# A change to a kernel

A Trainium2 kernel in raw Bass. Each change is traced through the code before it is run; then its result is given, and at the end why.

## The inputs

From the reference program:

~~~python
kernel_name = 'mk_xattn_seq_d1_seqx_r2_e61799'
_drawn_inputs = setup_inputs
def setup_inputs(seed: int=0):
    np.random.seed(seed)
    _w = jnp.asarray
    def _rec_inputs():
        import jax
        import jax.numpy as jnp
        _rk = jax.random.key(seed)
        x = -0.0003482 + 1 * jax.random.normal(jax.random.fold_in(_rk, 1), (2, 2048, 576), jnp.float32)
        _lenS = 2048 - jax.random.randint(jax.random.fold_in(_rk, 7), (2,), 0, max(1, 2048 // 4) + 1, jnp.int32)
        _lenS2 = 128 - jax.random.randint(jax.random.fold_in(_rk, 8), (2,), 0, max(1, 128 // 4) + 1, jnp.int32)
        _ctx_1152P = jax.random.normal(jax.random.fold_in(_rk, 11), (2, 16, 576), jnp.float32)
        _ctx_1152c = jax.random.dirichlet(jax.random.fold_in(_rk, 511), 0.3 * jnp.ones((16,), jnp.float32), (2, 128))
        _ctx_1152t = jnp.einsum('bsk,bkd->bsd', _ctx_1152c, _ctx_1152P)
        _ctx_1152t = _ctx_1152t * jax.lax.rsqrt(jnp.mean(jnp.square(_ctx_1152t)) + 1e-12) * 0.953939
        ctx_1152 = -0.000348611 + 1.00001 * (_ctx_1152t + 0.3 * jax.random.normal(jax.random.fold_in(_rk, 611), (2, 128, 576), jnp.float32))
        return (x, ctx_1152)
    x, ctx_1152 = _rec_inputs()
    def _L0_xattn_setup():
        import jax, jax.numpy as jnp
        import numpy as np
        HEADS = 16
        NUM_VIP = 136
        VIP_SCALE = 1.0
        def _heads(x, h):
            b, s, d = x.shape
            return x.reshape(b, s, h, d // h).transpose(0, 2, 1, 3)
        def _sdpa(q, k, v):
            scale = 1.0 / jnp.sqrt(jnp.asarray(q.shape[-1], q.dtype))
            scores = jnp.einsum('bhqd,bhkd->bhqk', q, k) * scale
            attn = jax.nn.softmax(scores, axis=-1)
            return jnp.einsum('bhqk,bhkd->bhqd', attn, v)
        key = jax.random.key(seed)
        ks = jax.random.split(key, 9)
        d = 576
        w = 0.02
        return {'hidden_states': jax.random.normal(ks[0], (2, 4096, d), jnp.float32), 'encoder_hidden_states': jax.random.normal(ks[1], (2, 286, d), jnp.float32), 'Wq': jax.random.normal(ks[2], (d, d), jnp.float32) * w, 'Wk': jax.random.normal(ks[3], (d, d), jnp.float32) * w, 'Wv': jax.random.normal(ks[4], (d, d), jnp.float32) * w, 'Wo': jax.random.normal(ks[5], (d, d), jnp.float32) * w, 'Wk_vip': jax.random.normal(ks[6], (d, d), jnp.float32) * w, 'Wv_vip': jax.random.normal(ks[7], (d, d), jnp.float32) * w, 'Wo_vip': jax.random.normal(ks[8], (d, d), jnp.float32) * w}
    _L0_xattn_all = _L0_xattn_setup()
    _L0_xattn_in = {k: v for k, v in _L0_xattn_all.items() if k in ('Wq', 'Wk', 'Wv', 'Wo', 'Wk_vip', 'Wv_vip', 'Wo_vip')}
    del _L0_xattn_all
    return {'x': x, 'ctx_1152': ctx_1152, 'L0_xattn_Wq': _L0_xattn_in['Wq'], 'L0_xattn_Wk': _L0_xattn_in['Wk'], 'L0_xattn_Wv': _L0_xattn_in['Wv'], 'L0_xattn_Wo': _L0_xattn_in['Wo'], 'L0_xattn_Wk_vip': _L0_xattn_in['Wk_vip'], 'L0_xattn_Wv_vip': _L0_xattn_in['Wv_vip'], 'L0_xattn_Wo_vip': _L0_xattn_in['Wo_vip']}
def setup_inputs(seed=0):
    import zlib
    import numpy as np
    out = dict(_drawn_inputs(seed))
    spreads = {}
    factors = {'L0_xattn_Wq': 3.091, 'L0_xattn_Wk': 5.936, 'L0_xattn_Wk_vip': 3.674}
    for name, (base, spread) in spreads.items():
        noise = np.random.default_rng([zlib.crc32(name.encode()), seed]).standard_normal(out[name].shape)
        drawn = base * np.exp(spread * noise) if base else spread * noise
        out[name] = jnp.asarray(drawn.astype(out[name].dtype))
    for name, factor in factors.items():
        out[name] = (out[name] * factor).astype(out[name].dtype)
    return out
~~~

## The kernel

This version passes the check below. Parts that the changes do not touch are left out, as marked.

~~~python
from contextlib import ExitStack
import numpy as np
import concourse.bass as bass
from concourse import mybir
F32 = mybir.dt.float32
F32R = mybir.dt.float32r
ALU = mybir.AluOpType
ACT = mybir.ActivationFunctionType
AX = mybir.AxisListType
NUM_VIP = 136
HEADS = 16
P = 128
TOK = 256
BLK = TOK // P
BATCHES = 2
PARTS = 3
CHUNKS = 5
SHARED = 4
VCOLS = 64
def channel_order(head_dim):
    order, sizes = [], []
    for c in range(CHUNKS):
# ... lines 23 to 28 left out
def output_order(head_dim):
    main = [head_dim * h + d for h in range(HEADS) for d in range(32)]
    return main + [head_dim * h + d for h in range(HEADS) for d in range(32, head_dim)]
def build(nc, dram, out):
    D = dram["wq"].shape[0]
    S = dram["x"].shape[1]
    HD = D // HEADS
    KEYS = dram["ctx"].shape[1] // BATCHES
    ENC = (KEYS - NUM_VIP) % KEYS
    VIP = KEYS - ENC
    STEPS = S // TOK
    FULL = D // P
    REST = D - FULL * P
    KC = FULL + 1
    HALF = D // 2
    SCALE = float(HD) ** -0.5
    _, SIZES = channel_order(HD)
    STARTS = [sum(SIZES[:c]) for c in range(CHUNKS)]
    WIDE = max(SIZES)
    LASTR = HD // SHARED
    QROWS = 3 * HD + 4
    MAXROW = 3 * HD
    TAIL = HD - 32
    ONB = HEADS * 32
    VIPCOL = ONB + 2 * HEADS * TAIL
    ONW = VIPCOL + HEADS * VIP
    PAIRS = HEADS // 2
    RING = 3
    assert REST == 64 == HEADS * TAIL and ONW == 6 * P and KEYS == P and HEADS * VIP == P
    assert HD + VIP + 2 <= VCOLS and QROWS <= P and sum(SIZES) == D
    def words(ap):
        return ap.bitcast(F32)
    with ExitStack() as ctx:
        def sem(name):
            return ctx.enter_context(nc.semaphore(name))
        def sb(name, shape, dt=F32, stack=ctx):
            return stack.enter_context(nc.sbuf_tensor(name, shape, dt))
        wq_hi = sb("wq_hi", [P, KC, D], F32R)
        wq_lo = sb("wq_lo", [P, KC, D], F32R)
        wo_hi = sb("wo_hi", [P, KC, D], F32R)
        wo_lo = sb("wo_lo", [P, KC, D], F32R)
        vw_hi = sb("vw_hi", [P, BATCHES, D], F32R)
        vw_lo = sb("vw_lo", [P, BATCHES, D], F32R)
        k_diag = sb("k_diag", [WIDE, BATCHES, CHUNKS, PARTS, KEYS], F32R)
        k_pack = sb("k_pack", [QROWS, HEADS, BATCHES, KEYS], F32R)
# ... lines 74 to 77 left out
        x_lo = sb("x_lo", [P, FULL, TOK], F32R)
        q_hi = sb("q_hi", [WIDE, CHUNKS, TOK], F32R)
        q_lo = sb("q_lo", [WIDE, CHUNKS, TOK], F32R)
        q_pack = sb("q_pack", [QROWS, BATCHES, HEADS, TOK], F32R)
        neg_max = sb("neg_max", [P, BLK, 2, HEADS])
        nm_hi = sb("nm_hi", [2 * HEADS, TOK], F32R)
        nm_lo = sb("nm_lo", [2 * HEADS, TOK], F32R)
        r_sums = sb("r_sums", [P, BLK, HEADS, 2])
        with ExitStack() as early:
            def st(name, shape, dt=F32):
                return sb(name, shape, dt, early)
            vv_diag = st("vv_diag", [P, BATCHES, KC, HEADS, VIP])
            raw_a = st("raw_a", [P, KC, D])
            raw_b = st("raw_b", [P, KC, D])
            ctx_t = st("ctx_t", [P, KC, BATCHES, KEYS])
            k_raw = st("k_raw", [WIDE, CHUNKS, BATCHES, KEYS])
            vv_t = st("vv_t", [P, KC, BATCHES, VIP])
            mask_part = st("mask_part", [P, PARTS])
            mask_head = st("mask_head", [P, KC, HEADS])
            marks_raw = st("marks_raw", [4, KEYS])
            marks = st("marks", [4, KEYS], F32R)
            v_const = st("v_const", [KEYS, VCOLS - HD])
            raw_c = st("raw_c", [P, KC, D])
        probs = sb("probs", [P, RING, 2, TOK])
        o_norm = sb("o_norm", [P, BLK, ONW])
        ot_hi = sb("ot_hi", [P, BLK, 6, P], F32R)
        ot_lo = sb("ot_lo", [P, BLK, 6, P], F32R)
        resid = sb("resid", [P, BLK, D])
        y = sb("y", [P, BLK, D])
        (ld_ctx, ld_wk, ld_wkv, ld_wv, ld_wvv, ld_wov, ld_wo, ld_wq, ld_small, vext_zero, vext_const, k_ps, kraw_rdy,
         khi_rdy, klo_rdy, marks_rdy, kpacked, kdiag_rdy, kraw_zero, v_ps, v_rdy, vv_ps, vv_rdy, diag_rdy, vw_ps, vwhi_rdy,
         vwlo_rdy, wqhi_rdy, wqlo_rdy, wohi_rdy, wolo_rdy) = (
            sem(n) for n in ("ld_ctx", "ld_wk", "ld_wkv", "ld_wv", "ld_wvv", "ld_wov", "ld_wo", "ld_wq", "ld_small",
                             "vext_zero", "vext_const", "k_ps", "kraw_rdy", "khi_rdy", "klo_rdy", "marks_rdy",
                             "kpacked", "kdiag_rdy", "kraw_zero", "v_ps", "v_rdy", "vv_ps", "vv_rdy", "diag_rdy", "vw_ps",
                             "vwhi_rdy", "vwlo_rdy", "wqhi_rdy", "wqlo_rdy", "wohi_rdy", "wolo_rdy"))
        x_in = [sem(f"x_in{b}") for b in range(BATCHES)]
        packed = [sem(f"packed{b}") for b in range(BATCHES)]
# ... lines 116 to 121 left out
        def ps(name, shape):
            return ctx.enter_context(nc.psum_tensor(name, shape, F32))
        s_bank = [ps(f"s_bank{i}", [P, 2, TOK]) for i in range(2)]
        v_bank = [ps(f"v_bank{t}", [P, PAIRS, VCOLS]) for t in range(BLK)]
        q_bank = [ps(f"q_bank{i}", [P, 512]) for i in range(2)]
        o_bank = [ps(f"o_bank{i}", [P, 512]) for i in range(2)]
        v_flat = [bank[:].rearrange("p h n -> p (h n)") for bank in v_bank]
        s_flat = [bank[:].rearrange("p a n -> p (a n)") for bank in s_bank]
        value_bank = [o_bank[0][:], o_bank[1][:], s_flat[0], s_flat[1]]
        vw_bank = [o_bank[0][:], o_bank[1][:], v_flat[0], v_flat[1]]
        block = ctx.enter_context(nc.Block())
        def size(kk):
            return P if kk < FULL else REST
        SMALLS = 5
        KPACKS = 3 * (PARTS + 1) + 1
        PACKS = 3 * (PARTS + 1)
        MAXES = 4
        JOBS = CHUNKS * BLK
# ... lines 140 to 142 left out
        def reach(eng, s, count):
            if not (isinstance(count, int) and count <= 0):
                eng.wait_ge(s, count)
        def steps(eng, first_last_and_between):
            first_last_and_between(0, False)
            with eng.Fori(1, STEPS - 1) as j:
                first_last_and_between(j, False)
            first_last_and_between(STEPS - 1, True)
        def next_unit(j, b):
            return (j, 1) if b == 0 else (j + 1, 0)
        def last_unit(j, b):
            return (j, 0) if b == 1 else (j - 1, 1)
        def has_last(j, b):
            return b == 1 or not (isinstance(j, int) and j == 0)
        END = (STEPS - 1, BATCHES - 1)
        @block.sync
        def _(sp):
# ... lines 160 to 175 left out
            def bring_max(j, b):
# ... lines 177 to 179 left out
                for r in range(4):
                    src, g = (nm_hi, nm_lo)[r // 2], r % 2
                    sp.dma_start(words(q_pack[MAXROW + r:MAXROW + r + 1, b, :, :]),
                                 words(src[g * HEADS:(g + 1) * HEADS, :])).then_inc(max_in[b], 16)
            def load_residual(j, b):
                reach(sp, y_rdy, 4 * (BATCHES * j + b))
                src = r_src[b, j] if isinstance(j, int) else r_src[b, bass.ds(j, 1)].rearrange("o p t e -> (o p) t e")
                sp.dma_start(resid[:], src).then_inc(res_in, 16)
            def store(j, b):
                sp.wait_ge(y_rdy, 4 * (BATCHES * j + b + 1))
# ... lines 190 to 224 left out
            load("wov", raw_b, ld_wov)
            sp.wait_ge(khi_rdy, 1)
            sp.wait_ge(klo_rdy, 1)
            for row, src in ((0, q_hi), (HD, q_hi), (2 * HD, q_lo)):
                for a in range(PARTS):
                    sp.dma_start(words(k_pack[row:row + HD, a:a + PARTS * (CHUNKS - 1) + 1:PARTS].rearrange("p h b k -> p h (b k)")),
                                 words(src[a * HD:(a + 1) * HD, :, :])).then_inc(kpacked, 16)
                sp.dma_start(words(k_pack[row:row + HD, HEADS - 1].rearrange("p b k -> p (b k)")),
                             words(src[PARTS * HD:PARTS * HD + LASTR, 0:SHARED, :])).then_inc(kpacked, 16)
# ... lines 234 to 241 left out
            def step(j, last):
                for b in range(BATCHES):
                    unit(j, b, last)
# ... lines 245 to 249 left out
        def _(pe):
# ... lines 251 to 285 left out
            def turn_max(j, b):
                u = BATCHES * j + b
                pe.wait_ge(guide_max, JOBS * (u + 1))
                reach(pe, p_rdy, PAIRS * u - 1)
                for t in range(BLK):
                    mm = pe.transpose(s_bank[0][0:2 * HEADS, 0, t * P:(t + 1) * P],
                                      neg_max[:, t].rearrange("p g h -> p (g h)"), ident[:])
                mm.then_inc(nmt_ps, 1)
            def scores(j, b, k):
                u = BATCHES * j + b
                if k == 0:
                    pe.wait_ge(packed[b], 16 * PACKS * (j + 1))
                    pe.wait_ge(max_in[b], 16 * MAXES * (j + 1))
                reach(pe, p_rdy, PAIRS * u + k - 1)
                for a in range(2):
                    mm = pe.matmul(s_bank[k % 2][:, a, :], k_pack[:, 2 * k + a, b, :], q_pack[:, b, 2 * k + a, :],
                                   start=True, stop=True)
                mm.then_inc(s_ps, 1)
            def values(j, b, k):
                u = BATCHES * j + b
# ... lines 306 to 314 left out
            def turn_o(j, b, t):
                u = BATCHES * j + b
                pe.wait_ge(on_rdy, 2 * BLK * u + BLK + t + 1)
                for half, chunks in enumerate((range(4), range(4, 6))):
                    if t == 0:
                        reach(pe, y_rdy, 4 * u - 1 + half)
                    else:
                        pe.wait_ge(otlo_rdy, 4 * u + 1 + half)
                    for c in chunks:
                        mm = pe.transpose(o_bank[half][:, (c % 4) * P:(c % 4 + 1) * P],
                                          o_norm[:, t, c * P:(c + 1) * P], ident[:])
                    mm.then_inc(ot_ps, 1)
            def output(j, b, t, n):
                u = BATCHES * j + b
                if t == 0:
                    pe.wait_ge(otlo_rdy, 4 * u + 3 + n)
                else:
                    pe.wait_ge(y_rdy, 4 * u + 1 + n)
# ... lines 333 to 341 left out
            def unit(j, b, last):
                nj, nb = next_unit(j, b)
                more, before = not (last and b == 1), has_last(j, b)
                for k in range(PAIRS):
                    if more and k == 0:
                        queries(nj, nb, 0)
                    scores(j, b, k)
                    if before and k == 0:
                        turn_o(*last_unit(j, b), 1)
                    if more and 0 < k < CHUNKS:
                        queries(nj, nb, k)
                    g = k - CHUNKS
                    if more and g >= 0:
                        guide(nj, nb, 4 * g)
                        guide(nj, nb, 4 * g + 1)
                    if before and g >= 0:
                        output(*last_unit(j, b), g // 2, g % 2)
                    if more and 0 <= g < 2:
                        guide(nj, nb, 4 * g + 2)
                        guide(nj, nb, 4 * g + 3)
                    if k >= 1:
                        values(j, b, k - 1)
                if more:
                    turn_max(nj, nb)
                values(j, b, PAIRS - 1)
                if before:
                    output(*last_unit(j, b), 1, 1)
                turn_o(j, b, 0)
            def keys(c):
                m, at, bank = SIZES[c], STARTS[c], q_bank[c % 2]
                if c >= 2:
# ... lines 373 to 382 left out
            def text_values(b, n):
                for kk in range(KC):
                    mm = pe.matmul(value_bank[2 * b + n][0:ENC, 0:HALF], ctx_t[0:size(kk), kk, b, 0:ENC],
                                   raw_c[0:size(kk), kk, n * HALF:(n + 1) * HALF], start=(kk == 0), stop=(kk == KC - 1))
                mm.then_inc(v_ps, 1)
            def vip_values():
                pe.wait_ge(ld_wvv, 32)
                n = BATCHES * VIP
                for e in range(KC):
                    for kk in range(KC):
                        mm = pe.matmul(v_flat[0][0:size(e), e * n:(e + 1) * n], raw_a[0:size(kk), kk, e * P:e * P + size(e)],
                                       ctx_t[0:size(kk), kk, :, ENC:KEYS], start=(kk == 0), stop=(kk == KC - 1))
                mm.then_inc(vv_ps, 1)
            def vip_weights(b, n):
                if b == 0:
                    pe.wait_ge(v_rdy, n + 1)
                    if n == 0:
                        pe.wait_ge(diag_rdy, BATCHES * KC)
                        pe.wait_ge(ld_wov, 32)
                for e in range(KC):
                    mm = pe.matmul(vw_bank[2 * b + n][:, 0:HALF], vv_diag[0:size(e), b, e, :, :],
                                   raw_b[0:size(e), e, n * HALF:(n + 1) * HALF], start=(e == 0), stop=(e == KC - 1))
                mm.then_inc(vw_ps, 1)
            pe.wait_ge(ld_ctx, 32)
            pe.wait_ge(ld_wk, 32)
            for c in range(CHUNKS):
                keys(c)
            pe.wait_ge(ld_wv, 32)
            for b in range(BATCHES):
                for n in range(2):
                    text_values(b, n)
            vip_values()
            pe.wait_ge(wqlo_rdy, 1)
            pe.wait_ge(kraw_rdy, CHUNKS)
            for c in range(CHUNKS):
                queries(0, 0, c)
            pe.wait_ge(kdiag_rdy, BATCHES * PARTS)
            pe.wait_ge(kpacked, 16 * KPACKS)
            guide(0, 0, 0)
            guide(0, 0, 1)
            vip_weights(0, 0)
            for i in range(2, 5):
                guide(0, 0, i)
            vip_weights(0, 1)
            for i in range(5, 8):
                guide(0, 0, i)
            vip_weights(1, 0)
            guide(0, 0, 8)
            guide(0, 0, 9)
            pe.wait_ge(ld_small, 16 * SMALLS)
            pe.wait_ge(v_rdy, 3)
            turn_max(0, 0)
            vip_weights(1, 1)
            pe.wait_ge(vext_const, 1)
            pe.wait_ge(v_rdy, 4)
            pe.wait_ge(vwlo_rdy, 4)
            pe.wait_ge(wolo_rdy, 1)
            def step(j, last):
                for b in range(BATCHES):
                    unit(j, b, last)
            steps(pe, step)
            turn_o(*END, 1)
            for t in range(BLK):
                for n in range(2):
                    output(*END, t, n)
        @block.gpsimd
        def _(pool):
            nc.gpsimd.memset(v_ext[:], 0.0).then_inc(vext_zero, 1)
            pool.wait_ge(ld_small, 16 * SMALLS)
            pool.wait_ge(vext_zero, 1)
            nc.gpsimd.tensor_copy(v_ext[:, :, :, HD:VCOLS].rearrange("p b h n -> p (b h) n"),
                                  v_const[:, None, :].to_broadcast([KEYS, BATCHES * HEADS, VCOLS - HD])).then_inc(vext_const, 1)
        @block.scalar
        def _(act):
            def split_x(j, b):
                u = BATCHES * j + b
                act.wait_ge(x_in[b], 48 * (j + 1))
                reach(act, q_ps, CHUNKS * u)
                nc.scalar.copy(x_hi[:], x_raw[:, b]).then_inc(xhi_rdy, 1)
            def queries(j, b, c):
                u = BATCHES * j + b
                act.wait_ge(q_ps, CHUNKS * u + c + 1)
                if c == 0:
                    reach(act, guide_ps, JOBS * u)
                    reach(act, packed[1 - b], 16 * PACKS * (j + b))
                nc.scalar.copy(q_hi[0:SIZES[c], c, :], q_bank[c % 2][0:SIZES[c], 0:TOK]).then_inc(qhi_rdy, 1)
            def split_max(j, b):
                u = BATCHES * j + b
                act.wait_ge(nmt_ps, u + 1)
                reach(act, max_in[1 - b], 16 * MAXES * (j + b))
                nc.scalar.copy(nm_hi[:], s_bank[0][0:2 * HEADS, 0, :]).then_inc(nmhi_rdy, 1)
# ... lines 474 to 478 left out
            def turned(j, b, t, half):
                u = BATCHES * j + b
                act.wait_ge(ot_ps, 4 * u + 2 * t + half + 1)
                reach(act, y_ps, 4 * u - 2 + 2 * t)
                a, z = (0, 4) if half == 0 else (4, 6)
                nc.scalar.copy(ot_hi[:, t, a:z], o_bank[half][:, 0:(z - a) * P].rearrange("p (c n) -> p c n", n=P)).then_inc(othi_rdy, 1)
            def unit(j, b, last):
                nj, nb = next_unit(j, b)
                more = not (last and b == 1)
                for k in range(PAIRS):
                    if more and k == 0:
                        queries(nj, nb, 0)
                    exponentials(j, b, k)
                    if has_last(j, b) and k == 0:
                        turned(*last_unit(j, b), 1, 0)
                        turned(*last_unit(j, b), 1, 1)
                    if more and 0 < k < CHUNKS:
                        queries(nj, nb, k)
                    if not last and k == CHUNKS:
                        split_x(j + 1, b)
                if more:
                    split_max(nj, nb)
                turned(j, b, 0, 0)
                turned(j, b, 0, 1)
            act.wait_ge(ld_wq, 48)
            nc.scalar.copy(wq_hi[:], raw_c[:]).then_inc(wqhi_rdy, 1)
            split_x(0, 0)
            act.wait_ge(ld_small, 16 * SMALLS)
            nc.scalar.copy(marks[:], marks_raw[:]).then_inc(marks_rdy, 1)
            act.wait_ge(kraw_rdy, CHUNKS)
            nc.scalar.copy(q_hi[:], k_raw[:].rearrange("p c b k -> p c (b k)")).then_inc(khi_rdy, 1)
            act.wait_ge(vext_zero, 1)
            for b in range(BATCHES):
                for n in range(2):
                    act.wait_ge(v_ps, 2 * b + n + 1)
                    nc.scalar.copy(v_ext[0:ENC, b, n * PAIRS:(n + 1) * PAIRS, 0:HD],
                                   value_bank[2 * b + n][0:ENC, 0:HALF].rearrange("p (h d) -> p h d", d=HD)).then_inc(v_rdy, 1)
            act.wait_ge(kpacked, 16 * KPACKS)
            for c in range(CHUNKS):
                queries(0, 0, c)
            split_x(0, 1)
            act.wait_ge(ld_wo, 48)
            nc.scalar.copy(wo_hi[:], raw_c[:]).then_inc(wohi_rdy, 1)
            def vip_weights(b, n):
                act.wait_ge(vw_ps, 2 * b + n + 1)
                nc.scalar.copy(vw_hi[:, b, n * HALF:(n + 1) * HALF], vw_bank[2 * b + n][:, 0:HALF]).then_inc(vwhi_rdy, 1)
            for n in range(3):
                vip_weights(n // 2, n % 2)
            split_max(0, 0)
            vip_weights(1, 1)
            act.wait_ge(wolo_rdy, 1)
            def step(j, last):
                for b in range(BATCHES):
                    unit(j, b, last)
            steps(act, step)
            turned(*END, 1, 0)
            turned(*END, 1, 1)
        @block.vector
        def _(dve):
            def split_x(j, b):
                u = BATCHES * j + b
                dve.wait_ge(xhi_rdy, u + 1)
                nc.vector.tensor_tensor(x_lo[:], x_raw[:, b, 0:FULL], x_hi[:, 0:FULL], ALU.subtract)
                nc.vector.tensor_tensor(x_hi[REST:P, FULL], x_raw[REST:P, b, FULL], x_hi[REST:P, FULL],
                                        ALU.subtract).then_inc(xlo_rdy, 1)
            def queries(j, b, c):
                u = BATCHES * j + b
                dve.wait_ge(qhi_rdy, CHUNKS * u + c + 1)
                nc.vector.tensor_tensor(q_lo[0:SIZES[c], c, :], q_bank[c % 2][0:SIZES[c], 0:TOK], q_hi[0:SIZES[c], c, :],
                                        ALU.subtract).then_inc(qlo_rdy, 1)
# ... lines 549 to 559 left out
            def split_max(j, b):
                u = BATCHES * j + b
                dve.wait_ge(nmhi_rdy, u + 1)
                nc.vector.tensor_tensor(nm_lo[:], s_bank[0][0:2 * HEADS, 0, :], nm_hi[:], ALU.subtract).then_inc(nmlo_rdy, 1)
# ... lines 564 to 594 left out
            def output(j, b, t, n):
                u = BATCHES * j + b
                dve.wait_ge(y_ps, 4 * u + 2 * t + n + 1)
                if t == 0 and n == 0:
                    dve.wait_ge(res_in, 16 * (u + 1))
                    reach(dve, y_out, 16 * u)
                cols = slice(n * HALF, (n + 1) * HALF)
                nc.vector.tensor_tensor(y[:, t, cols], o_bank[n][:, 0:HALF], resid[:, t, cols], ALU.add).then_inc(y_rdy, 1)
            def unit(j, b, last):
                nj, nb = next_unit(j, b)
                more = not (last and b == 1)
                before = has_last(j, b)
                for k in range(PAIRS):
                    if more and k < CHUNKS:
                        queries(nj, nb, k)
                    if before and k == 0:
                        turned(*last_unit(j, b), 1, 0)
                        turned(*last_unit(j, b), 1, 1)
                    if k == PAIRS // 2:
                        for t in range(BLK):
                            divide(j, b, 0, t)
                    g = k - CHUNKS
                    if more and g >= 0:
                        maximum(nj, nb, 4 * g)
                        maximum(nj, nb, 4 * g + 1)
                    if before and g >= 0:
                        output(*last_unit(j, b), g // 2, g % 2)
                    if more and 0 <= g < 2:
                        maximum(nj, nb, 4 * g + 2)
                        maximum(nj, nb, 4 * g + 3)
                    if not last and g == 1:
                        split_x(j + 1, b)
                if more:
                    split_max(nj, nb)
                divide(j, b, 1, 0)
                divide(j, b, 1, 1)
                if before:
                    output(*last_unit(j, b), 1, 1)
                turned(j, b, 0, 0)
                turned(j, b, 0, 1)
            def keys(c):
                dve.wait_ge(k_ps, c + 1)
                bank = q_bank[c % 2][0:SIZES[c]]
                nc.vector.tensor_copy(k_raw[0:SIZES[c], c, :, 0:ENC],
                                      bank[:, 0:BATCHES * KEYS].rearrange("p (b k) -> p b k", b=BATCHES)[:, :, 0:ENC])
                nc.vector.tensor_copy(k_raw[0:SIZES[c], c, :, ENC:KEYS],
                                      bank[:, BATCHES * KEYS:BATCHES * (KEYS + VIP)].rearrange("p (b k) -> p b k", b=BATCHES)).then_inc(kraw_rdy, 1)
            def vip_weights(b, n):
                dve.wait_ge(vwhi_rdy, 2 * b + n + 1)
                nc.vector.tensor_tensor(vw_lo[:, b, n * HALF:(n + 1) * HALF], vw_bank[2 * b + n][:, 0:HALF],
                                        vw_hi[:, b, n * HALF:(n + 1) * HALF], ALU.subtract).then_inc(vwlo_rdy, 1)
            nc.vector.memset(k_raw[:, CHUNKS - 1], 0.0).then_inc(kraw_zero, 1)
            dve.wait_ge(kraw_zero, 1)
            keys(0)
# ... lines 649 to 652 left out
            for c in range(2, CHUNKS):
                keys(c)
            dve.wait_ge(khi_rdy, 1)
            nc.vector.tensor_tensor(q_lo[:], k_raw[:].rearrange("p c b k -> p c (b k)"), q_hi[:], ALU.subtract).then_inc(klo_rdy, 1)
            dve.wait_ge(ld_small, 16 * SMALLS)
            for b in range(BATCHES):
                for a in range(PARTS):
                    nc.vector.tensor_scalar(k_diag[:, b, :, a, :], k_raw[:, :, b, :], mask_part[0:WIDE, a:a + 1],
                                            None, ALU.mult).then_inc(kdiag_rdy, 1)
            dve.wait_ge(vv_ps, 1)
            n = FULL * BATCHES * VIP
            nc.vector.tensor_copy(vv_t[:, 0:FULL], v_flat[0][:, 0:n].rearrange("p (c b k) -> p c b k", c=FULL, b=BATCHES)).then_inc(vv_rdy, 1)
            nc.vector.tensor_copy(vv_t[0:REST, FULL], v_flat[0][0:REST, n:n + BATCHES * VIP].rearrange("p (b k) -> p b k", b=BATCHES)).then_inc(vv_rdy, 1)
            dve.wait_ge(vv_rdy, 2)
            for b in range(BATCHES):
                for e in range(KC):
                    m = size(e)
                    nc.vector.tensor_tensor(vv_diag[0:m, b, e], vv_t[0:m, e, b, None, :].to_broadcast([m, HEADS, VIP]),
                                            mask_head[0:m, e, :, None].to_broadcast([m, HEADS, VIP]), ALU.mult).then_inc(diag_rdy, 1)
            for c in range(CHUNKS):
                queries(0, 0, c)
            maximum(0, 0, 0)
            maximum(0, 0, 1)
            vip_weights(0, 0)
            for i in range(2, 5):
                maximum(0, 0, i)
            vip_weights(0, 1)
            for i in range(5, 8):
                maximum(0, 0, i)
            vip_weights(1, 0)
            maximum(0, 0, 8)
            maximum(0, 0, 9)
            split_max(0, 0)
            vip_weights(1, 1)
            split_x(0, 1)
            dve.wait_ge(wohi_rdy, 1)
            nc.vector.tensor_tensor(wo_lo[:], raw_c[:], wo_hi[:], ALU.subtract).then_inc(wolo_rdy, 1)
            def step(j, last):
                for b in range(BATCHES):
                    unit(j, b, last)
            steps(dve, step)
            turned(*END, 1, 0)
            turned(*END, 1, 1)
            for t in range(BLK):
                for n in range(2):
                    output(*END, t, n)
def kernel(x, ctx_1152, L0_xattn_Wq, L0_xattn_Wk, L0_xattn_Wv, L0_xattn_Wo, L0_xattn_Wk_vip, L0_xattn_Wv_vip,
# ... lines 700 to 703 left out
    B, S, D = x.shape
# ... lines 705 to 710 left out
    def turned(w, rows=slice(None), cols=slice(None)):
        return c(np.asarray(w).T[rows][:, cols])
    mask_part = np.zeros((P, PARTS), np.float32)
    for a in range(PARTS):
        mask_part[a * hd:(a + 1) * hd, a] = 1
    mask_head = np.zeros((P, D // P + 1, HEADS), np.float32)
# ... lines 717 to 741 left out
    dram = {n: nc.dram_tensor(f"in_{n}", a.shape, F32, kind="ExternalInput").ap() for n, a in arrays.items()}
    out = nc.dram_tensor("out", (B, S, D), F32, kind="ExternalOutput").ap()
# ... lines 744 to 747 left out
~~~

## The check

Each version is built for the chip and then run in the instruction-level simulator with its race detector on. The run must end, and the outputs must be finite and agree with the reference within bounds. A version can fail by a data race, a semaphore race, a deadlock, NaN or inf, wrong values, a read of memory that it has not written, or a refusal by the build. The simulator fills memory that was never written with NaN and refuses most reads of bytes that still belong to an earlier tile.

## Change 1, to the kernel above

~~~diff
--- before.py
+++ after.py
@@ -78,7 +78,9 @@
         x_lo = sb("x_lo", [P, FULL, TOK], F32R)
         q_hi = sb("q_hi", [WIDE, CHUNKS, TOK], F32R)
         q_lo = sb("q_lo", [WIDE, CHUNKS, TOK], F32R)
-        q_pack = sb("q_pack", [QROWS, BATCHES, HEADS, TOK], F32R)
+        q_pack = sb("q_pack", [WIDE, BATCHES, HEADS, TOK], F32R)
+        k_hi = q_pack[:, 1, 0:CHUNKS, :]
+        k_lo = q_pack[:, 1, CHUNKS:2 * CHUNKS, :]
         neg_max = sb("neg_max", [P, BLK, 2, HEADS])
         nm_hi = sb("nm_hi", [2 * HEADS, TOK], F32R)
         nm_lo = sb("nm_lo", [2 * HEADS, TOK], F32R)
@@ -86,18 +88,18 @@
         with ExitStack() as early:
             def st(name, shape, dt=F32):
                 return sb(name, shape, dt, early)
-            vv_diag = st("vv_diag", [P, BATCHES, KC, HEADS, VIP])
             raw_a = st("raw_a", [P, KC, D])
-            raw_b = st("raw_b", [P, KC, D])
             ctx_t = st("ctx_t", [P, KC, BATCHES, KEYS])
             k_raw = st("k_raw", [WIDE, CHUNKS, BATCHES, KEYS])
+            raw_c = st("raw_c", [P, KC, D])
             vv_t = st("vv_t", [P, KC, BATCHES, VIP])
+            vv_diag = st("vv_diag", [P, BATCHES, KC, HEADS, VIP])
+            raw_b = st("raw_b", [P, KC, D])
             mask_part = st("mask_part", [P, PARTS])
             mask_head = st("mask_head", [P, KC, HEADS])
             marks_raw = st("marks_raw", [4, KEYS])
             marks = st("marks", [4, KEYS], F32R)
             v_const = st("v_const", [KEYS, VCOLS - HD])
-            raw_c = st("raw_c", [P, KC, D])
         probs = sb("probs", [P, RING, 2, TOK])
         o_norm = sb("o_norm", [P, BLK, ONW])
         ot_hi = sb("ot_hi", [P, BLK, 6, P], F32R)
@@ -105,11 +107,11 @@
         resid = sb("resid", [P, BLK, D])
         y = sb("y", [P, BLK, D])
         (ld_ctx, ld_wk, ld_wkv, ld_wv, ld_wvv, ld_wov, ld_wo, ld_wq, ld_small, vext_zero, vext_const, k_ps, kraw_rdy,
-         khi_rdy, klo_rdy, marks_rdy, kpacked, kdiag_rdy, kraw_zero, v_ps, v_rdy, vv_ps, vv_rdy, diag_rdy, vw_ps, vwhi_rdy,
+         khi_rdy, klo_rdy, marks_rdy, kpacked, kdiag0_rdy, kdiag1_rdy, kraw_zero, v_ps, v_rdy, vv_ps, vv_rdy, diag_rdy, vw_ps, vwhi_rdy,
          vwlo_rdy, wqhi_rdy, wqlo_rdy, wohi_rdy, wolo_rdy) = (
             sem(n) for n in ("ld_ctx", "ld_wk", "ld_wkv", "ld_wv", "ld_wvv", "ld_wov", "ld_wo", "ld_wq", "ld_small",
                              "vext_zero", "vext_const", "k_ps", "kraw_rdy", "khi_rdy", "klo_rdy", "marks_rdy",
-                             "kpacked", "kdiag_rdy", "kraw_zero", "v_ps", "v_rdy", "vv_ps", "vv_rdy", "diag_rdy", "vw_ps",
+                             "kpacked", "kdiag0_rdy", "kdiag1_rdy", "kraw_zero", "v_ps", "v_rdy", "vv_ps", "vv_rdy", "diag_rdy", "vw_ps",
                              "vwhi_rdy", "vwlo_rdy", "wqhi_rdy", "wqlo_rdy", "wohi_rdy", "wolo_rdy"))
         x_in = [sem(f"x_in{b}") for b in range(BATCHES)]
         packed = [sem(f"packed{b}") for b in range(BATCHES)]
@@ -128,7 +130,6 @@
         v_flat = [bank[:].rearrange("p h n -> p (h n)") for bank in v_bank]
         s_flat = [bank[:].rearrange("p a n -> p (a n)") for bank in s_bank]
         value_bank = [o_bank[0][:], o_bank[1][:], s_flat[0], s_flat[1]]
-        vw_bank = [o_bank[0][:], o_bank[1][:], v_flat[0], v_flat[1]]
         block = ctx.enter_context(nc.Block())
         def size(kk):
             return P if kk < FULL else REST
@@ -182,6 +183,8 @@
                     sp.dma_start(words(q_pack[MAXROW + r:MAXROW + r + 1, b, :, :]),
                                  words(src[g * HEADS:(g + 1) * HEADS, :])).then_inc(max_in[b], 16)
             def load_residual(j, b):
+                if isinstance(j, int) and j == 0 and b == 0:
+                    sp.wait_ge(wolo_rdy, 1)
                 reach(sp, y_rdy, 4 * (BATCHES * j + b))
                 src = r_src[b, j] if isinstance(j, int) else r_src[b, bass.ds(j, 1)].rearrange("o p t e -> (o p) t e")
                 sp.dma_start(resid[:], src).then_inc(res_in, 16)
@@ -225,7 +228,7 @@
             load("wov", raw_b, ld_wov)
             sp.wait_ge(khi_rdy, 1)
             sp.wait_ge(klo_rdy, 1)
-            for row, src in ((0, q_hi), (HD, q_hi), (2 * HD, q_lo)):
+            for row, src in ((0, k_hi), (HD, k_hi), (2 * HD, k_lo)):
                 for a in range(PARTS):
                     sp.dma_start(words(k_pack[row:row + HD, a:a + PARTS * (CHUNKS - 1) + 1:PARTS].rearrange("p h b k -> p h (b k)")),
                                  words(src[a * HD:(a + 1) * HD, :, :])).then_inc(kpacked, 16)
@@ -298,7 +301,7 @@
                     pe.wait_ge(max_in[b], 16 * MAXES * (j + 1))
                 reach(pe, p_rdy, PAIRS * u + k - 1)
                 for a in range(2):
-                    mm = pe.matmul(s_bank[k % 2][:, a, :], k_pack[:, 2 * k + a, b, :], q_pack[:, b, 2 * k + a, :],
+                    mm = pe.matmul(s_bank[k % 2][:, a, :], k_pack[:, 2 * k + a, b, :], q_pack[0:QROWS, b, 2 * k + a, :],
                                    start=True, stop=True)
                 mm.then_inc(s_ps, 1)
             def values(j, b, k):
@@ -316,7 +319,9 @@
                 u = BATCHES * j + b
                 pe.wait_ge(on_rdy, 2 * BLK * u + BLK + t + 1)
                 for half, chunks in enumerate((range(4), range(4, 6))):
-                    if t == 0:
+                    if isinstance(u, int) and u == 0 and t == 0:
+                        pe.wait_ge(vwlo_rdy, 3 + half)
+                    elif t == 0:
                         reach(pe, y_rdy, 4 * u - 1 + half)
                     else:
                         pe.wait_ge(otlo_rdy, 4 * u + 1 + half)
@@ -326,6 +331,9 @@
                     mm.then_inc(ot_ps, 1)
             def output(j, b, t, n):
                 u = BATCHES * j + b
+                if isinstance(u, int) and u == 0 and t == 0 and n == 0:
+                    pe.wait_ge(wolo_rdy, 1)
+                    pe.wait_ge(vwlo_rdy, 4)
                 if t == 0:
                     pe.wait_ge(otlo_rdy, 4 * u + 3 + n)
                 else:
@@ -342,31 +350,49 @@
             def unit(j, b, last):
                 nj, nb = next_unit(j, b)
                 more, before = not (last and b == 1), has_last(j, b)
-                for k in range(PAIRS):
+                def last_output(g):
+                    if before:
+                        output(*last_unit(j, b), g // 2, g % 2)
+                    else:
+                        vip_weights(g // 2, g % 2)
+                def next_guide(i):
+                    if more:
+                        guide(nj, nb, i)
+                for k in range(CHUNKS):
                     if more and k == 0:
                         queries(nj, nb, 0)
                     scores(j, b, k)
-                    if before and k == 0:
-                        turn_o(*last_unit(j, b), 1)
-                    if more and 0 < k < CHUNKS:
+                    if before and k < BLK:
+                        turn_o(*last_unit(j, b), k)
+                    if more and k > 0:
                         queries(nj, nb, k)
-                    g = k - CHUNKS
-                    if more and g >= 0:
-                        guide(nj, nb, 4 * g)
-                        guide(nj, nb, 4 * g + 1)
-                    if before and g >= 0:
-                        output(*last_unit(j, b), g // 2, g % 2)
-                    if more and 0 <= g < 2:
-                        guide(nj, nb, 4 * g + 2)
-                        guide(nj, nb, 4 * g + 3)
                     if k >= 1:
                         values(j, b, k - 1)
+                if more and b == 0 and isinstance(j, int) and j == 0:
+                    pe.wait_ge(kdiag1_rdy, PARTS)
+                scores(j, b, 5)
+                last_output(0)
+                next_guide(0)
+                next_guide(1)
+                values(j, b, 4)
+                next_guide(2)
+                next_guide(3)
+                scores(j, b, 6)
+                values(j, b, 5)
+                next_guide(4)
+                next_guide(5)
+                last_output(1)
+                next_guide(6)
+                next_guide(7)
+                scores(j, b, 7)
+                values(j, b, 6)
+                next_guide(8)
+                next_guide(9)
+                last_output(2)
                 if more:
                     turn_max(nj, nb)
-                values(j, b, PAIRS - 1)
-                if before:
-                    output(*last_unit(j, b), 1, 1)
-                turn_o(j, b, 0)
+                values(j, b, 7)
+                last_output(3)
             def keys(c):
                 m, at, bank = SIZES[c], STARTS[c], q_bank[c % 2]
                 if c >= 2:
@@ -394,54 +420,46 @@
                                        ctx_t[0:size(kk), kk, :, ENC:KEYS], start=(kk == 0), stop=(kk == KC - 1))
                 mm.then_inc(vv_ps, 1)
             def vip_weights(b, n):
-                if b == 0:
-                    pe.wait_ge(v_rdy, n + 1)
-                    if n == 0:
-                        pe.wait_ge(diag_rdy, BATCHES * KC)
-                        pe.wait_ge(ld_wov, 32)
+                if b == 0 and n == 0:
+                    pe.wait_ge(diag_rdy, BATCHES * KC)
+                    pe.wait_ge(ld_wov, 32)
+                    pe.wait_ge(v_rdy, 2)
+                if b == 1:
+                    pe.wait_ge(vwlo_rdy, n + 1)
                 for e in range(KC):
-                    mm = pe.matmul(vw_bank[2 * b + n][:, 0:HALF], vv_diag[0:size(e), b, e, :, :],
+                    mm = pe.matmul(o_bank[n][:, 0:HALF], vv_diag[0:size(e), b, e, :, :],
                                    raw_b[0:size(e), e, n * HALF:(n + 1) * HALF], start=(e == 0), stop=(e == KC - 1))
                 mm.then_inc(vw_ps, 1)
             pe.wait_ge(ld_ctx, 32)
             pe.wait_ge(ld_wk, 32)
             for c in range(CHUNKS):
                 keys(c)
-            pe.wait_ge(ld_wv, 32)
-            for b in range(BATCHES):
-                for n in range(2):
-                    text_values(b, n)
-            vip_values()
             pe.wait_ge(wqlo_rdy, 1)
             pe.wait_ge(kraw_rdy, CHUNKS)
             for c in range(CHUNKS):
                 queries(0, 0, c)
-            pe.wait_ge(kdiag_rdy, BATCHES * PARTS)
+            pe.wait_ge(kdiag0_rdy, PARTS)
+            pe.wait_ge(ld_wv, 32)
+            for i in range(4):
+                guide(0, 0, 2 * i)
+                guide(0, 0, 2 * i + 1)
+                text_values(i // 2, i % 2)
             pe.wait_ge(kpacked, 16 * KPACKS)
-            guide(0, 0, 0)
-            guide(0, 0, 1)
-            vip_weights(0, 0)
-            for i in range(2, 5):
-                guide(0, 0, i)
-            vip_weights(0, 1)
-            for i in range(5, 8):
-                guide(0, 0, i)
-            vip_weights(1, 0)
             guide(0, 0, 8)
             guide(0, 0, 9)
             pe.wait_ge(ld_small, 16 * SMALLS)
             pe.wait_ge(v_rdy, 3)
             turn_max(0, 0)
-            vip_weights(1, 1)
+            vip_values()
+            pe.wait_ge(v_rdy, 4)
             pe.wait_ge(vext_const, 1)
-            pe.wait_ge(v_rdy, 4)
-            pe.wait_ge(vwlo_rdy, 4)
-            pe.wait_ge(wolo_rdy, 1)
+            pe.wait_ge(vv_rdy, 2)
             def step(j, last):
                 for b in range(BATCHES):
                     unit(j, b, last)
             steps(pe, step)
-            turn_o(*END, 1)
+            for t in range(BLK):
+                turn_o(*END, t)
             for t in range(BLK):
                 for n in range(2):
                     output(*END, t, n)
@@ -452,6 +470,18 @@
             pool.wait_ge(vext_zero, 1)
             nc.gpsimd.tensor_copy(v_ext[:, :, :, HD:VCOLS].rearrange("p b h n -> p (b h) n"),
                                   v_const[:, None, :].to_broadcast([KEYS, BATCHES * HEADS, VCOLS - HD])).then_inc(vext_const, 1)
+            pool.wait_ge(kraw_rdy, CHUNKS)
+            for a in range(PARTS):
+                nc.gpsimd.tensor_scalar(k_diag[:, 1, :, a, :], k_raw[:, :, 1, :], mask_part[0:WIDE, a:a + 1],
+                                        None, ALU.mult).then_inc(kdiag1_rdy, 1)
+            pool.wait_ge(vv_rdy, 2)
+            for b in range(BATCHES):
+                for e in range(KC):
+                    m = size(e)
+                    nc.gpsimd.tensor_tensor(vv_diag[0:m, b, e], vv_t[0:m, e, b, None, :].to_broadcast([m, HEADS, VIP]),
+                                            mask_head[0:m, e, :, None].to_broadcast([m, HEADS, VIP]), ALU.mult).then_inc(diag_rdy, 1)
+            pool.wait_ge(wohi_rdy, 1)
+            nc.gpsimd.tensor_tensor(wo_lo[:], raw_c[:], wo_hi[:], ALU.subtract).then_inc(wolo_rdy, 1)
         @block.scalar
         def _(act):
             def split_x(j, b):
@@ -482,6 +512,9 @@
                 reach(act, y_ps, 4 * u - 2 + 2 * t)
                 a, z = (0, 4) if half == 0 else (4, 6)
                 nc.scalar.copy(ot_hi[:, t, a:z], o_bank[half][:, 0:(z - a) * P].rearrange("p (c n) -> p c n", n=P)).then_inc(othi_rdy, 1)
+            def vip_weights(b, n):
+                act.wait_ge(vw_ps, 2 * b + n + 1)
+                nc.scalar.copy(vw_hi[:, b, n * HALF:(n + 1) * HALF], o_bank[n][:, 0:HALF]).then_inc(vwhi_rdy, 1)
             def unit(j, b, last):
                 nj, nb = next_unit(j, b)
                 more = not (last and b == 1)
@@ -489,50 +522,49 @@
                     if more and k == 0:
                         queries(nj, nb, 0)
                     exponentials(j, b, k)
-                    if has_last(j, b) and k == 0:
-                        turned(*last_unit(j, b), 1, 0)
-                        turned(*last_unit(j, b), 1, 1)
+                    if has_last(j, b) and k < BLK:
+                        turned(*last_unit(j, b), k, 0)
+                        turned(*last_unit(j, b), k, 1)
                     if more and 0 < k < CHUNKS:
                         queries(nj, nb, k)
                     if not last and k == CHUNKS:
                         split_x(j + 1, b)
+                    if not has_last(j, b):
+                        if k == 2:
+                            act.wait_ge(ld_wo, 48)
+                            nc.scalar.copy(wo_hi[:], raw_c[:]).then_inc(wohi_rdy, 1)
+                        if k >= CHUNKS:
+                            vip_weights((k - CHUNKS) // 2, (k - CHUNKS) % 2)
                 if more:
                     split_max(nj, nb)
-                turned(j, b, 0, 0)
-                turned(j, b, 0, 1)
+                if not has_last(j, b):
+                    vip_weights(1, 1)
+                    act.wait_ge(wolo_rdy, 1)
             act.wait_ge(ld_wq, 48)
             nc.scalar.copy(wq_hi[:], raw_c[:]).then_inc(wqhi_rdy, 1)
             split_x(0, 0)
             act.wait_ge(ld_small, 16 * SMALLS)
             nc.scalar.copy(marks[:], marks_raw[:]).then_inc(marks_rdy, 1)
             act.wait_ge(kraw_rdy, CHUNKS)
-            nc.scalar.copy(q_hi[:], k_raw[:].rearrange("p c b k -> p c (b k)")).then_inc(khi_rdy, 1)
+            nc.scalar.copy(k_hi, k_raw[:].rearrange("p c b k -> p c (b k)")).then_inc(khi_rdy, 1)
+            for c in range(CHUNKS):
+                queries(0, 0, c)
             act.wait_ge(vext_zero, 1)
             for b in range(BATCHES):
                 for n in range(2):
                     act.wait_ge(v_ps, 2 * b + n + 1)
                     nc.scalar.copy(v_ext[0:ENC, b, n * PAIRS:(n + 1) * PAIRS, 0:HD],
                                    value_bank[2 * b + n][0:ENC, 0:HALF].rearrange("p (h d) -> p h d", d=HD)).then_inc(v_rdy, 1)
-            act.wait_ge(kpacked, 16 * KPACKS)
-            for c in range(CHUNKS):
-                queries(0, 0, c)
-            split_x(0, 1)
-            act.wait_ge(ld_wo, 48)
-            nc.scalar.copy(wo_hi[:], raw_c[:]).then_inc(wohi_rdy, 1)
-            def vip_weights(b, n):
-                act.wait_ge(vw_ps, 2 * b + n + 1)
-                nc.scalar.copy(vw_hi[:, b, n * HALF:(n + 1) * HALF], vw_bank[2 * b + n][:, 0:HALF]).then_inc(vwhi_rdy, 1)
-            for n in range(3):
-                vip_weights(n // 2, n % 2)
+                    if b == 1 and n == 0:
+                        split_x(0, 1)
             split_max(0, 0)
-            vip_weights(1, 1)
-            act.wait_ge(wolo_rdy, 1)
             def step(j, last):
                 for b in range(BATCHES):
                     unit(j, b, last)
             steps(act, step)
-            turned(*END, 1, 0)
-            turned(*END, 1, 1)
+            for t in range(BLK):
+                turned(*END, t, 0)
+                turned(*END, t, 1)
         @block.vector
         def _(dve):
             def split_x(j, b):
@@ -604,34 +636,38 @@
                 nj, nb = next_unit(j, b)
                 more = not (last and b == 1)
                 before = has_last(j, b)
-                for k in range(PAIRS):
-                    if more and k < CHUNKS:
+                def last_output(g):
+                    if before:
+                        output(*last_unit(j, b), g // 2, g % 2)
+                    else:
+                        vip_weights(g // 2, g % 2)
+                def next_maximum(i):
+                    if more:
+                        maximum(nj, nb, i)
+                for k in range(CHUNKS):
+                    if more:
                         queries(nj, nb, k)
-                    if before and k == 0:
-                        turned(*last_unit(j, b), 1, 0)
-                        turned(*last_unit(j, b), 1, 1)
-                    if k == PAIRS // 2:
-                        for t in range(BLK):
-                            divide(j, b, 0, t)
-                    g = k - CHUNKS
-                    if more and g >= 0:
-                        maximum(nj, nb, 4 * g)
-                        maximum(nj, nb, 4 * g + 1)
-                    if before and g >= 0:
-                        output(*last_unit(j, b), g // 2, g % 2)
-                    if more and 0 <= g < 2:
-                        maximum(nj, nb, 4 * g + 2)
-                        maximum(nj, nb, 4 * g + 3)
-                    if not last and g == 1:
-                        split_x(j + 1, b)
+                    if before and k < BLK:
+                        turned(*last_unit(j, b), k, 0)
+                        turned(*last_unit(j, b), k, 1)
+                for t in range(BLK):
+                    divide(j, b, 0, t)
+                last_output(0)
+                for i in range(6):
+                    next_maximum(i)
+                last_output(1)
+                next_maximum(6)
+                next_maximum(7)
+                if not last:
+                    split_x(j + 1, b)
+                next_maximum(8)
+                next_maximum(9)
+                last_output(2)
                 if more:
                     split_max(nj, nb)
                 divide(j, b, 1, 0)
                 divide(j, b, 1, 1)
-                if before:
-                    output(*last_unit(j, b), 1, 1)
-                turned(j, b, 0, 0)
-                turned(j, b, 0, 1)
+                last_output(3)
             def keys(c):
                 dve.wait_ge(k_ps, c + 1)
                 bank = q_bank[c % 2][0:SIZES[c]]
@@ -641,7 +677,7 @@
                                       bank[:, BATCHES * KEYS:BATCHES * (KEYS + VIP)].rearrange("p (b k) -> p b k", b=BATCHES)).then_inc(kraw_rdy, 1)
             def vip_weights(b, n):
                 dve.wait_ge(vwhi_rdy, 2 * b + n + 1)
-                nc.vector.tensor_tensor(vw_lo[:, b, n * HALF:(n + 1) * HALF], vw_bank[2 * b + n][:, 0:HALF],
+                nc.vector.tensor_tensor(vw_lo[:, b, n * HALF:(n + 1) * HALF], o_bank[n][:, 0:HALF],
                                         vw_hi[:, b, n * HALF:(n + 1) * HALF], ALU.subtract).then_inc(vwlo_rdy, 1)
             nc.vector.memset(k_raw[:, CHUNKS - 1], 0.0).then_inc(kraw_zero, 1)
             dve.wait_ge(kraw_zero, 1)
@@ -653,46 +689,28 @@
             for c in range(2, CHUNKS):
                 keys(c)
             dve.wait_ge(khi_rdy, 1)
-            nc.vector.tensor_tensor(q_lo[:], k_raw[:].rearrange("p c b k -> p c (b k)"), q_hi[:], ALU.subtract).then_inc(klo_rdy, 1)
+            nc.vector.tensor_tensor(k_lo, k_raw[:].rearrange("p c b k -> p c (b k)"), k_hi, ALU.subtract).then_inc(klo_rdy, 1)
             dve.wait_ge(ld_small, 16 * SMALLS)
-            for b in range(BATCHES):
-                for a in range(PARTS):
-                    nc.vector.tensor_scalar(k_diag[:, b, :, a, :], k_raw[:, :, b, :], mask_part[0:WIDE, a:a + 1],
-                                            None, ALU.mult).then_inc(kdiag_rdy, 1)
+            for c in range(CHUNKS):
+                queries(0, 0, c)
+                if c < PARTS:
+                    nc.vector.tensor_scalar(k_diag[:, 0, :, c, :], k_raw[:, :, 0, :], mask_part[0:WIDE, c:c + 1],
+                                            None, ALU.mult).then_inc(kdiag0_rdy, 1)
+            for i in range(JOBS):
+                maximum(0, 0, i)
+            split_max(0, 0)
+            split_x(0, 1)
             dve.wait_ge(vv_ps, 1)
             n = FULL * BATCHES * VIP
             nc.vector.tensor_copy(vv_t[:, 0:FULL], v_flat[0][:, 0:n].rearrange("p (c b k) -> p c b k", c=FULL, b=BATCHES)).then_inc(vv_rdy, 1)
             nc.vector.tensor_copy(vv_t[0:REST, FULL], v_flat[0][0:REST, n:n + BATCHES * VIP].rearrange("p (b k) -> p b k", b=BATCHES)).then_inc(vv_rdy, 1)
-            dve.wait_ge(vv_rdy, 2)
-            for b in range(BATCHES):
-                for e in range(KC):
-                    m = size(e)
-                    nc.vector.tensor_tensor(vv_diag[0:m, b, e], vv_t[0:m, e, b, None, :].to_broadcast([m, HEADS, VIP]),
-                                            mask_head[0:m, e, :, None].to_broadcast([m, HEADS, VIP]), ALU.mult).then_inc(diag_rdy, 1)
-            for c in range(CHUNKS):
-                queries(0, 0, c)
-            maximum(0, 0, 0)
-            maximum(0, 0, 1)
-            vip_weights(0, 0)
-            for i in range(2, 5):
-                maximum(0, 0, i)
-            vip_weights(0, 1)
-            for i in range(5, 8):
-                maximum(0, 0, i)
-            vip_weights(1, 0)
-            maximum(0, 0, 8)
-            maximum(0, 0, 9)
-            split_max(0, 0)
-            vip_weights(1, 1)
-            split_x(0, 1)
-            dve.wait_ge(wohi_rdy, 1)
-            nc.vector.tensor_tensor(wo_lo[:], raw_c[:], wo_hi[:], ALU.subtract).then_inc(wolo_rdy, 1)
             def step(j, last):
                 for b in range(BATCHES):
                     unit(j, b, last)
             steps(dve, step)
-            turned(*END, 1, 0)
-            turned(*END, 1, 1)
+            for t in range(BLK):
+                turned(*END, t, 0)
+                turned(*END, t, 1)
             for t in range(BLK):
                 for n in range(2):
                     output(*END, t, n)
~~~

### Trace

1. Hunks in order.
 - `q_pack` goes from QROWS=112 to WIDE partitions. `k_hi` and `k_lo` become views of `q_pack[:, 1, 0:5]` and `[:, 1, 5:10]`.
 - The early tensors are reordered, so later tensors alias different ones.
 - `kdiag_rdy` splits into `kdiag0_rdy` and `kdiag1_rdy`; `vw_bank` goes.
 - `load_residual` gains a `wolo_rdy` wait. The k_pack DMAs read `k_hi`/`k_lo`. `scores` reads `q_pack[0:QROWS]`.
 - PE: `turn_o`, `output`, `unit`, `vip_weights` (now in `o_bank[n]`) and the prologue are reordered.
 - Pool takes `k_diag` batch 1, `vv_diag` and `wo_lo`.
 - ACT and DVE: units and prologues are reordered to match.

2. Shapes. D=576 and HD=36; LASTR=9. `channel_order` is partly left out, but the k_pack DMAs read rows 0..107 plus 9 rows of four chunks. That fits sizes 117,117,117,117,108 (sum 576) and WIDE=117. `q_pack` bytes per partition are unchanged, and rows 108..111 for the max still exist. The matmul contracts 112 rows on both sides. `k_hi` is [117,5,256], equal to the rearranged `k_raw`, whose chunk 4 is zeroed first. Total space does not grow.

3. Are `k_hi`/`k_lo` overwritten in `q_pack[:,1]` before the k_pack DMAs have read them? Batch 0 packing writes `q_pack[:,0]`, which is disjoint. Batch 1 packing needs the q_hi/q_lo of unit 1, which come from PE `queries(0,1,c)`. PE issues those after `pe.wait_ge(kpacked, 16 * KPACKS)`, so the chain kpacked, PE, ACT, DVE, SP orders it. `pack` itself is left out, but its input data cannot exist earlier. The dropped ACT wait on `kpacked` protected `q_hi`, which no longer holds keys.

4. Aliasing, in bytes from the start of the early region. Early: raw_a 0–11520, ctx_t –16640, k_raw –21760, raw_c –33280, vv_t –33600, vv_diag –38720, raw_b –50240. Late: probs 0–6144, o_norm –12288, ot_hi –18432, ot_lo –24576, resid –29184, y –33792.
 - probs on raw_a: the last printed reader is `vip_values`. ACT writes after `s_ps` from `scores`, later on PE; the Trainium skill's tensor engine page says MATMULs start and complete in program order. PE also waits `vv_rdy` 2.
 - o_norm on raw_a and ctx_t: DVE has passed `dve.wait_ge(vv_ps, 1)`.

5. ot_hi lies on ctx_t and k_raw, and Pool now reads k_raw for batch 1, perhaps late. ACT first writes ot_hi in unit (0,1), after `ot_ps` from `turn_o(0,0,0)`. PE passed `pe.wait_ge(kdiag1_rdy, PARTS)` before `scores(0,0,5)`, so those reads are finished.

6. ot_lo lies on k_raw and raw_c, and Pool reads raw_c for `wo_lo`. DVE writes ot_lo after `othi_rdy`, while ACT ends unit (0,0) with `act.wait_ge(wolo_rdy, 1)`. Closed. resid lies wholly in raw_c; its first DMA sits behind `sp.wait_ge(wolo_rdy, 1)`. y touches raw_c, vv_t and 192 bytes of vv_diag. Its first write follows `y_ps` from `output(0,0,0,0)`, which waits `wolo_rdy` 1 and `vwlo_rdy` 4; diag_rdy and the vip matmuls precede. raw_b now lies past every late tensor.

7. PSUM in the prologue. Text values go to o_bank 0,1 and s_bank 0,1. The bank of `guide` is left out. `turn_max` into s_bank[0] waits `v_rdy` 3; `scores(0,0,1)` into s_bank[1] follows `v_rdy` 4. `vip_values` in v_bank[0] is cleared by `vv_rdy` 2 before `values`. vip (0,n) waits `v_rdy` 2; vip (1,n) waits `vwlo_rdy` n+1. `turn_o(0,0,0)` half h waits `vwlo_rdy` 3+h, the subtract that empties o_bank[h]. Two engines in one bank are therefore always separated here.

8. Is there a cycle in the prologue? DVE does keys, klo, queries and kdiag0, then maxima. PE's guides 0..7 need those and `ld_wv`. ACT does queries before draining text values. Guide 8 waits `kpacked`, which SP can reach from khi/klo. If SP waits for text matmuls before loading wo (left out), v_ps 4 still comes before the kpacked wait. `split_x(0,1)` on ACT needs q_ps 5, already reached. DVE's split_max follows nmhi, and its vv copy follows `vip_values`, issued after turn_max. No printed line closes a cycle.

9. Unit (0,0), by hand. `wohi_rdy` comes at ACT k=2 after `ld_wo`; Pool finishes vv_diag from vv_rdy, then wo_lo. PE: scores 5, vip 0, guides 0–1, values 4, guides 2–3, scores 6, values 5, guides 4–5, vip 1, guides 6–7, scores 7, values 6, guides 8–9, vip 2, turn_max, values 7, vip 3. ACT: exp 5, split_x, vip 0; exp 6, vip 1; exp 7, vip 2; split_max; vip 3. DVE: divide, vip 0, max 0–5, vip 1, max 6–7, split_x, max 8–9, vip 2, split_max, divide, vip 3. Guides 6–7 need maxima 4–5, ahead of DVE's vip 1; scores 7 needs exp 5. vip 2 needs vwlo 1. Each wait points backwards. ACT's `wolo_rdy` wait needs only Pool and wohi.

10. Does SP's new wait on `wolo_rdy` block a load needed for it? wolo needs packed[0], max_in[0] and ld_wo from the earlier load phase, then ACT k=2. The call's place in SP is left out; only a call ahead of those would stall.

11. Middle unit. PE issues turn_o(last,0) at k=0 and (last,1) at k=1. At u=1, half 0 waits y_rdy 3 and half 1 waits 4. t=1 waits otlo 5 and 6, from DVE's k=0 `turned`. ACT handles t=1 before queries 1, and DVE takes queries 1 first; neither needs the other reversed. Output waits otlo 7 and 8, after t=1 is drained. Counts of ot_ps, otlo, y_rdy keep their order. `divide` is left out; its half 0 follows both `turned` calls on DVE, and so both turn_o reads of o_norm.

12. Last trip: END has more=False; PE, ACT and DVE each run both blocks and four outputs afterwards. Counters balance.

13. Pool operands are all SBUF, so the PSUM ban is respected. Its three jobs read other engines' data behind kraw_rdy, ld_small, vv_rdy 2 and wohi_rdy. Its own outputs are not re-read on Pool, so the warning in the Trainium skill's GPSIMD engine page about unsynchronised cores does not bite. Whether the builder objects to an F32R output there the Trainium skill does not say.

14. Weighing: no fault survives. The riskiest new access is ot_lo and resid over raw_c while Pool still forms wo_lo; `act.wait_ge(wolo_rdy, 1)` and `sp.wait_ge(wolo_rdy, 1)` close it. Residual risk sits in the unseen SP order and `guide`. The forecast is a pass.

Verdict before the run: it passes the check (chance of passing: 82 in 100).

### Result

The version passed the check.

## Why change 1 passed

A near version failed with a semaphore race:

~~~text
SemaphoreRace: PE (I-462) waits for semaphore $117 kdiag_rdy >= 3, which can be met by Pool (I-2220) (incremented it to 1) and also by DVE (I-2743) (incremented it to 6): on hardware the wait may pass after either.
~~~

From that version to this one (the hunks that bear on the fault; one other is left out):

~~~diff
--- before.py
+++ after.py
@@ -108,9 +108,9 @@
         y = sb("y", [P, BLK, D])
         (ld_ctx, ld_wk, ld_wkv, ld_wv, ld_wvv, ld_wov, ld_wo, ld_wq, ld_small, vext_zero, vext_const, k_ps, kraw_rdy,
-         khi_rdy, klo_rdy, marks_rdy, kpacked, kdiag_rdy, kraw_zero, v_ps, v_rdy, vv_ps, vv_rdy, diag_rdy, vw_ps, vwhi_rdy,
+         khi_rdy, klo_rdy, marks_rdy, kpacked, kdiag0_rdy, kdiag1_rdy, kraw_zero, v_ps, v_rdy, vv_ps, vv_rdy, diag_rdy, vw_ps, vwhi_rdy,
          vwlo_rdy, wqhi_rdy, wqlo_rdy, wohi_rdy, wolo_rdy) = (
             sem(n) for n in ("ld_ctx", "ld_wk", "ld_wkv", "ld_wv", "ld_wvv", "ld_wov", "ld_wo", "ld_wq", "ld_small",
                              "vext_zero", "vext_const", "k_ps", "kraw_rdy", "khi_rdy", "klo_rdy", "marks_rdy",
-                             "kpacked", "kdiag_rdy", "kraw_zero", "v_ps", "v_rdy", "vv_ps", "vv_rdy", "diag_rdy", "vw_ps",
+                             "kpacked", "kdiag0_rdy", "kdiag1_rdy", "kraw_zero", "v_ps", "v_rdy", "vv_ps", "vv_rdy", "diag_rdy", "vw_ps",
                              "vwhi_rdy", "vwlo_rdy", "wqhi_rdy", "wqlo_rdy", "wohi_rdy", "wolo_rdy"))
         x_in = [sem(f"x_in{b}") for b in range(BATCHES)]
@@ -368,5 +370,5 @@
                         values(j, b, k - 1)
                 if more and b == 0 and isinstance(j, int) and j == 0:
-                    pe.wait_ge(kdiag_rdy, BATCHES * PARTS)
+                    pe.wait_ge(kdiag1_rdy, PARTS)
                 scores(j, b, 5)
                 last_output(0)
@@ -437,5 +439,5 @@
             for c in range(CHUNKS):
                 queries(0, 0, c)
-            pe.wait_ge(kdiag_rdy, PARTS)
+            pe.wait_ge(kdiag0_rdy, PARTS)
             pe.wait_ge(ld_wv, 32)
             for i in range(4):
@@ -472,5 +474,5 @@
             for a in range(PARTS):
                 nc.gpsimd.tensor_scalar(k_diag[:, 1, :, a, :], k_raw[:, :, 1, :], mask_part[0:WIDE, a:a + 1],
-                                        None, ALU.mult).then_inc(kdiag_rdy, 1)
+                                        None, ALU.mult).then_inc(kdiag1_rdy, 1)
             pool.wait_ge(vv_rdy, 2)
             for b in range(BATCHES):
@@ -694,5 +696,5 @@
                 if c < PARTS:
                     nc.vector.tensor_scalar(k_diag[:, 0, :, c, :], k_raw[:, :, 0, :], mask_part[0:WIDE, c:c + 1],
-                                            None, ALU.mult).then_inc(kdiag_rdy, 1)
+                                            None, ALU.mult).then_inc(kdiag0_rdy, 1)
             for i in range(JOBS):
                 maximum(0, 0, i)
~~~

The place most likely to break is the split of the `k_diag` work between two engines. DVE writes batch 0 (three `tensor_scalar`, one per `c < PARTS`) and Pool writes batch 1 (three more). Nothing orders the two engines' increments against each other.

In the near version both incremented `kdiag_rdy`, so the count ran to 6, and PE's early wait for `PARTS`, 3, could be met by an increment of either engine. The message says so: Pool (I-2220) raised it to 1 and DVE (I-2743) to 6, and either can meet the wait at I-462. One Pool increment beside DVE's first two would satisfy it while the last part of batch 0 of `k_diag` is unwritten. Whether the first guides then read unwritten `k_diag` the print does not show (the body of `guide` is left out).

This version counts the producers apart: DVE increments `kdiag0_rdy`, Pool `kdiag1_rdy`. `pe.wait_ge(kdiag0_rdy, PARTS)` now means all of batch 0, and `pe.wait_ge(kdiag1_rdy, PARTS)` before `scores(0, 0, 5)` means all of batch 1.

The deciding rule is that, where every increment of the semaphore is 1, an increment which a wait does not count must be ordered after the wait or after the increments that it counts; the message shows it broken. In the kernel before the change, DVE made all six increments and PE waited for `BATCHES * PARTS`, 6, so a single total was sound.

On a chip. No chip run of this version is shown, and a pass in the simulator leaves that open.

The trace in hindsight. The forecast was right. Steps 4 to 9 carried it: the byte offsets recount correctly and the waits quoted there close the aliasing and bank risks. Step 5 used `kdiag1_rdy` and step 8 `kdiag0`, but no step asked which engines increment each semaphore, so the risk the near version shows was not tested.

Step 12 is false: "PE, ACT and DVE each run both blocks and four outputs afterwards". ACT runs only four `turned` calls after `steps`; PE and DVE alone run the four outputs.

Steps 7, 8 and 9 lean on the left-out `guide`, step 2 on the left-out chunk sizes, and step 10 on SP's left-out order. The pass settles, for the simulator, the doubts of step 10 and of step 13 on Pool's F32R output.

To carry over. When work counted by one semaphore is divided between two engines and a wait asks for only part of the total, list every engine that increments that semaphore and check that only the intended increments can meet the wait.
